# A change to a kernel

A Trainium2 kernel in Tile for eight cores. Each change is traced through the code before it is run; then its result is given, and at the end why.

## The inputs

From the reference program:

~~~python
kernel_name = 'mk_adaln_d1_jaxref_r8_25ebad'
~~~

The reference program's inputs, by name, type and shape, before any split over the cores:

~~~text
L0_attn_hidden_states: bfloat16 [8, 256, 256]
L0_attn_Wq: bfloat16 [256, 256]
L0_attn_Wk: bfloat16 [64, 256]
L0_attn_Wv: bfloat16 [64, 256]
L0_attn_Wo: bfloat16 [256, 256]
L0_ffn_gate_w: bfloat16 [16, 256]
L0_ffn_expert_bias: bfloat16 [16]
L0_ffn_w1: bfloat16 [16, 256, 176]
L0_ffn_w2: bfloat16 [16, 176, 256]
L0_ffn_w3: bfloat16 [16, 256, 176]
L0_ffn_sw1: bfloat16 [256, 352]
L0_ffn_sw2: bfloat16 [352, 256]
L0_ffn_sw3: bfloat16 [256, 352]
L0_c: bfloat16 [8, 256]
L0_wmod: bfloat16 [256, 1536]
~~~

## The kernel

This version passes the check below.

~~~python
import numpy as np
import ml_dtypes
import concourse.bass as bass
from concourse import mybir
from concourse.kernels.custom_comms.mesh import tile_mesh_allgather_device
BF = mybir.dt.bfloat16
F32 = mybir.dt.float32
AF = mybir.ActivationFunctionType
OP = mybir.AluOpType
AX = mybir.AxisListType
EIGHT = ("core_a", "core_b", "hbm")
def input_shard_spec():
    return {
        "L0_attn_hidden_states": (EIGHT, None, None),
        "L0_c": (EIGHT, None),
    }
def _rope_tables():
    inv = (1.0 / np.float32(1000000.0) ** (np.arange(0, 32, 2, dtype=np.float32) / np.float32(32))).astype(np.float32)
    fr = np.arange(256, dtype=np.float32)[:, None] * inv[None, :]
    cos = np.concatenate([np.cos(fr), np.cos(fr)], 1)
    sin = np.concatenate([-np.sin(fr), np.sin(fr)], 1)
    t = np.stack([cos, sin], 1).astype(np.float32)
    return np.ascontiguousarray(t.reshape(2, 128, 2, 32).transpose(1, 0, 2, 3).reshape(128, 128))
NEG = -30000.0
C_ID, C_MA, C_MB, C_B20, C_B21, C_L, C_F = range(7)
def _consts():
    c = np.zeros((128, 8, 128), np.float32)
    c[:, C_ID] = np.eye(128)
    r = np.arange(128) % 64
    w = np.arange(128)
    c[:, C_MA] = np.where(w[None] <= r[:, None], 0.0, NEG)
    c[:, C_MB] = np.where((w[None] >= r[:, None] + 1) & (w[None] <= r[:, None] + 64), 0.0, NEG)
    t = np.arange(128)
    b20 = np.zeros((128, 128))
    b20[t[64:], t[64:] - 64] = 1
    b20[:64, 0] = 1
    b21 = np.zeros((128, 128))
    b21[t[:64], t[:64] + 64] = 1
    b21[64:, 0] = 1
    c[:, C_B20] = b20
    c[:, C_B21] = b21
    c[:, C_L, 127] = 1
    c[:, C_F, 0] = 1
    c[:64, 7, :64] = np.eye(64)
    c[64:, 7, 64:] = np.eye(64) - np.kron(np.eye(2), np.full((32, 32), 1.0 / 32))
    return c.reshape(128, 8 * 128).astype(ml_dtypes.bfloat16)
def kernel(tc, ins, outs):
    nc = tc.nc
    out = outs[0]
    x_d = ins["L0_attn_hidden_states"]
    c_d = ins["L0_c"]
    V, S, G, T, SP = nc.vector, nc.scalar, nc.gpsimd, nc.tensor, nc.sync
    const_d = nc.inline_tensor(_consts(), name="k_consts")
    rope_d = nc.inline_tensor(_rope_tables(), name="k_rope")
    ET = mybir.EngineType
    with tc.sbuf_pool(name="sb", bufs=1) as sb, tc.psum_pool(name="ps", bufs=1) as pp:
        def bank(n, shape, dt=F32, name="bank"):
            return pp.tile(shape, dt, tag=f"b{n}", name=name)
        def t(shape, dt, name):
            return sb.tile(shape, dt, name=name, tag=name)
        with tc.manual_schedule(engines={ET.PE, ET.Activation, ET.DVE, ET.Pool, ET.SP}):
            _body(tc, nc, ins, out, t, bank, sb, const_d, rope_d)
def _body(tc, nc, ins, out, t, bank, sb, const_d, rope_d):
    x_d = ins["L0_attn_hidden_states"]
    c_d = ins["L0_c"]
    V, S, G, T, SP = nc.vector, nc.scalar, nc.gpsimd, nc.tensor, nc.sync
    S.preload_act_table_set("exp_and_others")
    x = t([128, 2, 256], BF, "x")
    SP.dma_start(out=x[:], in_=x_d[0].rearrange("(t p) f -> p t f", p=128))
    wmod = t([128, 2, 1536], BF, "wmod")
    wmod_v = ins["L0_wmod"][:, :].rearrange("(p j) f -> p j f", p=128)
    SP.dma_start(out=wmod[:, :, 0:512], in_=wmod_v[:, :, 0:512])
    con = t([128, 7, 128], BF, "con")
    conv = const_d[:, :].rearrange("p (a b) -> p a b", a=8)
    idt = t([128, 128], BF, "idt")
    S.dma_start(out=idt[:], in_=conv[:, 0])
    idn = idt[:]
    cT = t([128, 2], BF, "cT")
    G.dma_start(out=cT[:], in_=c_d[0].rearrange("(p j) -> p j", p=128))
    wq = t([128, 2, 256], BF, "wq")
    SP.dma_start(out=wq[:], in_=ins["L0_attn_Wq"][:, :].rearrange("(t p) f -> p t f", p=128))
    wkv = t([128, 256], BF, "wkv")
    S.dma_start(out=wkv[0:64, :], in_=ins["L0_attn_Wk"][:, :])
    S.dma_start(out=wkv[64:128, :], in_=ins["L0_attn_Wv"][:, :])
    cen = t([128, 128], BF, "cen")
    SP.dma_start(out=cen[:], in_=conv[:, 7])
    rope = t([128, 2, 2, 32], F32, "rope")
    SP.dma_start(out=rope[:], in_=rope_d[:, :].rearrange("p (a b c) -> p a b c", a=2, b=2))
    SP.dma_start(out=con[:], in_=conv[:, 0:7])
    SP.dma_start(out=wmod[:, :, 512:1536], in_=wmod_v[:, :, 512:1536])
    wo = t([128, 2, 256], BF, "wo")
    SP.dma_start(out=wo[:], in_=ins["L0_attn_Wo"][:, :].rearrange("(t p) f -> p t f", p=128))
    gw = t([16, 256], BF, "gw")
    SP.dma_start(out=gw[:], in_=ins["L0_ffn_gate_w"][:, :])
    eb = t([128, 16], BF, "eb")
    SP.dma_start(out=eb[:], in_=ins["L0_ffn_expert_bias"][:].unsqueeze(0).to_broadcast([128, 16]))
    sw13 = t([128, 2, 2, 352], BF, "sw13")
    SP.dma_start(out=sw13[:, 0], in_=ins["L0_ffn_sw1"][:, :].rearrange("(j p) f -> p j f", p=128))
    SP.dma_start(out=sw13[:, 1], in_=ins["L0_ffn_sw3"][:, :].rearrange("(j p) f -> p j f", p=128))
    w13 = t([128, 2, 2, 16, 176], BF, "w13")
    for m, nm_ in ((0, "L0_ffn_w1"), (1, "L0_ffn_w3")):
        v = ins[nm_][:, :, :].rearrange("e (j p) i -> j p e i", p=128)
        for j in range(2):
            SP.dma_start(out=w13[:, m, j], in_=v[j])
    sw2 = t([128, 3, 256], BF, "sw2")
    SP.dma_start(out=sw2[:, 0:2], in_=ins["L0_ffn_sw2"][0:256, :].rearrange("(t p) d -> p t d", p=128))
    SP.dma_start(out=sw2[0:96, 2], in_=ins["L0_ffn_sw2"][256:352, :])
    w2 = t([128, 22, 256], BF, "w2")
    w2v = ins["L0_ffn_w2"][:, :, :].rearrange("e i d -> (e i) d").rearrange("(p t) d -> p t d", p=128)
    SP.dma_start(out=w2[:], in_=w2v)
    vn = t([128, 2, 2, 33], BF, "vn")
    G.memset(vn[:, :, :, 32:33], 1.0)
    g3 = t([128, 25, 256], BF, "g3")
    G.memset(g3[96:128, 24], 0.0)
    cmp = t([128, 2, 4, 4], F32, "cmp")
    G.memset(cmp[:], 0.0)
    mhalf = t([128, 1], F32, "mhalf")
    G.memset(mhalf[:], -0.5)
    def rsqrt(dst, v):
        G.tensor_scalar(dst, v, 1e-5, None, OP.add)
        G.tensor_tensor(dst, dst, mhalf[:, 0:1], OP.pow)
    st = t([128, 2, 6], F32, "st")
    mv = t([128, 2, 2], F32, "mv")
    rs = t([128, 2], F32, "rs")
    xh = t([128, 2, 256], BF, "xh")
    th = t([128, 2], F32, "th")
    S.activation(th[:], cT[:], AF.Tanh, scale=0.5)
    ch = t([128, 2], F32, "ch")
    scf = t([128, 2], F32, "scf")
    sc = t([128, 3, 2], BF, "sc")
    res = t([128, 2, 2], F32, "res")
    for tt in range(2):
        V.bn_stats(st[:, tt], x[:, tt])
    for tt in range(2):
        V.bn_aggr(mv[:, tt], st[:, tt])
        rsqrt(rs[:, tt:tt + 1], mv[:, tt, 1:2])
    V.tensor_scalar(ch[:], cT[:], 0.5, None, OP.mult)
    V.scalar_tensor_tensor(scf[:], th[:], 1.0, ch[:], OP.add, OP.mult)
    V.tensor_copy(sc[:, 0], scf[:])
    for tt in range(2):
        V.tensor_scalar(xh[:, tt], x[:, tt], mv[:, tt, 0:1], rs[:, tt:tt + 1], OP.subtract, OP.mult)
    G.tensor_tensor(res[:, 0], scf[:], sc[:, 0], OP.subtract)
    G.tensor_copy(sc[:, 1], res[:, 0])
    G.tensor_tensor(res[:, 1], res[:, 0], sc[:, 1], OP.subtract)
    G.tensor_copy(sc[:, 2], res[:, 1])
    scb = t([128, 3, 2, 128], BF, "scb")
    G.tensor_copy(scb[:], sc[:].unsqueeze(3).to_broadcast([128, 3, 2, 128]))
    wqkvT = t([128, 2, 384], BF, "wqkvT")
    wps = bank(1, [128, 2, 256], BF, name="wT_ps")
    wps2 = bank(6, [128, 2, 128], name="wT2_ps")
    for j in range(2):
        for ot in range(2):
            T.transpose(wps[:, j, ot * 128:(ot + 1) * 128], wq[:, ot, j * 128:(j + 1) * 128], idn)
    S.copy(wqkvT[:, :, 0:256], wps[:])
    mps = bank(0, [128, 4], name="mod_ps")
    for n in range(4):
        for k in range(2):
            T.matmul(mps[:, n:n + 1], wmod[:, k, n * 128:(n + 1) * 128], sc[:, 0, k:k + 1], start=(k == 0), stop=(k == 1))
    hps = []
    for tt in range(2):
        ps = [bank(n, [128, 128], BF, name="hT_ps") for n in ((2, 7), (3, 1))[tt]]
        hps.append(ps)
        for j in range(2):
            T.transpose(ps[j][:], xh[:, tt, j * 128:(j + 1) * 128], idn)
    for j in range(2):
        T.matmul(wps2[:, j], wkv[:, j * 128:(j + 1) * 128], cen[:], start=True, stop=True)
    S.copy(wqkvT[:, :, 256:384], wps2[:])
    sa = t([128, 2], F32, "sa")
    ca1 = t([128, 2], F32, "ca1")
    V.tensor_copy(sa[:], mps[:, 0:2])
    V.tensor_scalar(ca1[:], mps[:, 2:4], 1.0, None, OP.add)
    hT = t([128, 2, 256], BF, "hT")
    for tt in range(2):
        S.activation(hT[:, 1, tt * 128:(tt + 1) * 128], hps[tt][1][:], AF.Identity, bias=sa[:, 1:2], scale=ca1[:, 1:2])
        V.tensor_scalar(hT[:, 0, tt * 128:(tt + 1) * 128], hps[tt][0][:], ca1[:, 0:1], sa[:, 0:1], OP.mult, OP.add)
    qps = []
    for tt in range(2):
        qp = bank(4 + tt, [128, 384], name="qkv_ps")
        qps.append(qp)
        for j in range(2):
            T.matmul(qp[:], hT[:, j, tt * 128:(tt + 1) * 128], wqkvT[:, j], start=(j == 0), stop=(j == 1))
    m2 = bank(6, [128, 2, 3], name="ga_ps")
    for j in range(2):
        for k in range(2):
            T.matmul(m2[:, j], wmod[:, k, 512 + j * 128: 512 + (j + 1) * 128], sc[:, :, k], start=(k == 0), stop=(k == 1))
    gas = t([128, 2], F32, "gas")
    gaf = t([128, 2], F32, "gaf")
    gb = t([128, 256], F32, "gb")
    def floor_mag(eng, dst, g, shape, name):
        ab = t(shape, F32, name + "_ab")
        eng.tensor_scalar(ab[:], g[:], 0.25, -0.25, OP.max, OP.add)
        sn = t(shape, F32, name + "_sn")
        eng.tensor_scalar(sn[:], g[:], -0.25, None, OP.min)
        eng.tensor_tensor(ab[:], ab[:], sn[:], OP.add)
        eng.tensor_scalar(sn[:], g[:], 0.0, 0.5, OP.is_ge, OP.mult)
        eng.tensor_tensor(dst[:], ab[:], sn[:], OP.add)
    sps = []
    for i in range(4):
        sp = bank(i, [128, 4, 128], name="s_ps")
        sps.append(sp)
        T.matmul(sp[:, 1:4], idn, con[:, C_MB].unsqueeze(1).to_broadcast([128, 3, 128]), start=True, stop=False, skip_group_check=True)
        T.matmul(sp[:, 0], idn, con[:, C_MA], start=False, stop=False, skip_group_check=True)
    gb_ps = bank(7, [128, 256], name="gb_ps")
    for n in range(6):
        T.matmul(gb_ps[:], scb[:, n // 2, n % 2], wmod[:, n % 2, 1280:1536], start=(n == 0), stop=(n == 5))
    m3 = bank(6, [128, 4], name="mod2_ps")
    for n in range(4):
        for k in range(2):
            base = 768 + n * 128
            T.matmul(m3[:, n:n + 1], wmod[:, k, base: base + 128], sc[:, 0, k:k + 1], start=(k == 0), stop=(k == 1))
    qf = t([128, 2, 12, 32], F32, "qf")
    sq = t([128, 2, 12, 32], F32, "sq")
    for tt in range(2):
        S.copy(qf[:, tt].rearrange("p h d -> p (h d)"), qps[tt][:])
    for tt in range(2):
        S.activation(sq[:, tt], qf[:, tt], AF.Square)
    gb0 = t([128, 256], F32, "gb0")
    S.preload_act_table_set("sqrt_and_others")
    S.copy(gb0[:], gb_ps[:])
    ra = t([128, 2, 10, 32], F32, "ra")
    rb = t([128, 2, 10, 32], F32, "rb")
    rr = t([128, 2, 10, 32], F32, "rr")
    s1 = t([128, 2, 10], F32, "s1")
    s2 = t([128, 2, 12], F32, "s2")
    mq = t([128, 2, 12], F32, "mq")
    G.memset(mq[:], 0.0)
    eps6 = t([128, 1], F32, "eps6")
    G.memset(eps6[:], 1e-6)
    sdq = t([128, 2, 12], F32, "sdq")
    var = t([128, 2, 12], F32, "var")
    rq = t([128, 2, 12], F32, "rq")
    nb = t([128, 2, 2], F32, "nb")
    qs = t([128, 2, 4, 128], BF, "qs")
    qkT = t([128, 4, 256], BF, "qkT")
    dga = t([128, 2, 128], BF, "dga")
    def rope_mul(eng, tt, a, e):
        n = e - a
        eng.tensor_tensor(ra[:, tt, a:e], qf[:, tt, a:e], rope[:, tt, 0].unsqueeze(1).to_broadcast([128, n, 32]), OP.mult)
        for z in range(2):
            eng.tensor_tensor(rb[:, tt, a:e, z * 16:(z + 1) * 16], qf[:, tt, a:e, (1 - z) * 16:(2 - z) * 16],
                              rope[:, tt, 1, z * 16:(z + 1) * 16].unsqueeze(1).to_broadcast([128, n, 16]), OP.mult)
    def rope_add(eng, tt, a, e):
        eng.tensor_tensor(rr[:, tt, a:e], ra[:, tt, a:e], rb[:, tt, a:e], OP.add)
    def stats(tt):
        V.tensor_reduce(s2[:, tt], sq[:, tt], AX.X, OP.add)
        V.tensor_reduce(s1[:, tt], rr[:, tt], AX.X, OP.add)
    def stats2(tt):
        V.scalar_tensor_tensor(mq[:, tt, 0:10], s1[:, tt], 1.0 / 1024, s1[:, tt], OP.mult, OP.mult)
    def stats3(tt):
        V.scalar_tensor_tensor(var[:, tt], s2[:, tt], 1.0 / 32, mq[:, tt], OP.mult, OP.subtract)
        S.activation(sdq[:, tt], var[:, tt], AF.Sqrt, bias=eps6[:])
    def stats4(tt):
        V.reciprocal(rq[:, tt], sdq[:, tt])
        G.tensor_tensor(nb[:, tt], s1[:, tt, 8:10], rq[:, tt, 8:10], OP.mult)
        G.tensor_scalar(nb[:, tt], nb[:, tt], -1.0 / 32, None, OP.mult)
        G.tensor_tensor(vn[:, tt, :, 0:32], qf[:, tt, 10:12], rq[:, tt, 10:12].unsqueeze(2).to_broadcast([128, 2, 32]), OP.mult)
    def qnorm(tt):
        V.tensor_tensor(qs[:, tt, 0:2].rearrange("p a (h d) -> p (a h) d", d=32), rr[:, tt, 0:8],
                        rq[:, tt, 0:8].unsqueeze(2).to_broadcast([128, 8, 32]), OP.mult)
    def knorm(tt):
        for a in range(2):
            S.activation(qs[:, tt, 2 + a].rearrange("p (r d) -> p r d", d=32), rr[:, tt, 8 + a].unsqueeze(1).to_broadcast([128, 4, 32]),
                         AF.Identity, bias=nb[:, tt, a:a + 1], scale=rq[:, tt, 8 + a:9 + a])
    def knorm1():
        for a in range(2):
            V.tensor_scalar(qs[:, 1, 2 + a].rearrange("p (r d) -> p r d", d=32), rr[:, 1, 8 + a].unsqueeze(1).to_broadcast([128, 4, 32]),
                            rq[:, 1, 8 + a:9 + a], nb[:, 1, a:a + 1], OP.mult, OP.add)
    def qktrans(tt):
        pt = bank(4 + tt, [128, 4, 128], BF, name="qkT_ps")
        for a in range(4):
            T.transpose(pt[:, a], qs[:, tt, a], idn)
        V.tensor_copy(qkT[:, :, tt * 128:(tt + 1) * 128], pt[:])
    woT = t([128, 2, 256], BF, "woT")
    gT = t([128, 2, 16], BF, "gT")
    vw_ps = bank(7, [128, 4, 66], name="vw_ps")
    B = {(0, 0): C_ID, (0, 1): C_L, (1, 0): C_ID, (1, 1): C_F, (2, 0): C_B20, (2, 1): C_B21, (3, 0): C_F, (3, 1): C_ID}
    vw = t([128, 4, 66], BF, "vw")
    def emit_vw():
        for b in range(4):
            for tt in range(2):
                T.matmul(vw_ps[:, b], con[:, B[b, tt]], vn[:, tt].rearrange("p h d -> p (h d)"), start=(tt == 0), stop=(tt == 1))
        S.copy(vw[:], vw_ps[:])
    scl = 256.0 / (np.sqrt(32.0) * 30.0)
    x2 = t([128, 2, 256], F32, "x2")
    st2 = t([128, 2, 6], F32, "st2")
    mv2 = t([128, 2, 2], F32, "mv2")
    rs2 = t([128, 2], F32, "rs2")
    sd2 = t([128, 2], F32, "sd2")
    eps5 = t([128, 1], F32, "eps5")
    G.memset(eps5[:], 1e-5)
    xh2 = t([128, 2, 2, 128], BF, "xh2")
    h2T = t([128, 2, 256], BF, "h2T")
    attT = t([128, 2, 256], BF, "attT")
    on = t([128, 4, 4, 32], BF, "on")
    ths, mxs, tms, prs, pTps, pTs, ops = ({} for _ in range(7))
    def scores(u):
        hf, i = divmod(u, 4)
        for b in (2 * hf, 2 * hf + 1):
            k0 = (0, 0, 64, 128)[b]
            for hh in range(2):
                T.matmul(sps[i][hh * 64:(hh + 1) * 64, b], qkT[32 * i:32 * i + 32, hh, 64 * b:64 * b + 64],
                         qkT[32 * i:32 * i + 32, 2 + hh, k0:k0 + 128], start=False, stop=True, skip_group_check=True,
                         tile_position=(32 * i, 64 * hh))
    def tanh(u):
        hf, i = divmod(u, 4)
        ths[u] = t([128, 2, 128], F32, f"th{u}")
        S.activation(ths[u][:], sps[i][:, 2 * hf:2 * hf + 2], AF.Tanh, scale=float(scl))
    def vmax(u):
        mxs[u] = t([128, 2], F32, f"mx{u}")
        V.tensor_reduce(mxs[u][:], ths[u][:], AX.X, OP.max)
    def vsub(u):
        tms[u] = t([128, 2, 128], F32, f"tm{u}")
        V.tensor_tensor(tms[u][:], ths[u][:], mxs[u][:].unsqueeze(2).to_broadcast([128, 2, 128]), OP.subtract)
    def exp(u):
        prs[u] = t([128, 2, 128], BF, f"pr{u}")
        S.activation(prs[u][:], tms[u][:], AF.Exp, scale=30.0)
    def ptrans(u):
        pTps[u] = bank(4 + u % 2, [128, 2, 128], BF, name="pT_ps")
        for b in range(2):
            T.transpose(pTps[u][:, b], prs[u][:, b], idn)
    def pcopy(u):
        pTs[u] = t([128, 2, 128], BF, f"pT{u}")
        S.copy(pTs[u][:], pTps[u][:])
    def pv(u):
        hf, i = divmod(u, 4)
        ops[u] = bank(6 + u % 2, [128, 2, 33], name="o_ps")
        for b in range(2):
            for hh in range(2):
                T.matmul(ops[u][hh * 64:(hh + 1) * 64, b], pTs[u][:, b, hh * 64:(hh + 1) * 64], vw[:, 2 * hf + b, 33 * hh:33 * hh + 33],
                         start=True, stop=True, tile_position=(0, 64 * hh))
    rcs = {}
    def orecip(u):
        rcs[u] = t([128, 2], F32, f"rc{u}")
        V.reciprocal(rcs[u][:], ops[u][:, :, 32])
    def omul(u):
        hf, i = divmod(u, 4)
        V.tensor_tensor(on[:, 2 * hf:2 * hf + 2, i], ops[u][:, :, 0:32], rcs[u][:].unsqueeze(2).to_broadcast([128, 2, 32]), OP.mult)
    def post1(tt):
        otp = bank(tt, [128, 2, 128], BF, name="oT_ps")
        for b in range(2):
            T.transpose(otp[:, b], on[:, 2 * tt + b].rearrange("p i d -> p (i d)"), idn)
        V.tensor_copy(attT[:, :, tt * 128:(tt + 1) * 128].rearrange("p h (b r) -> p b h r", b=2), otp[:].rearrange("p b (h r) -> p b h r", h=2))
    xps = []
    for tt in range(2):
        xps.append(None)
    def post2a(tt):
        xps[tt] = bank(2 + tt, [128, 256], name="wo_ps")
        T.matmul(xps[tt][:], idn, x[:, tt], start=True, stop=False)
    def post2(tt):
        for j in range(2):
            T.matmul(xps[tt][:], attT[:, j, tt * 128:(tt + 1) * 128], woT[:, j], start=False, stop=(j == 1))
        V.bn_stats(st2[:, tt], xps[tt][:])
        V.bn_aggr(mv2[:, tt], st2[:, tt])
    def post2b(tt):
        S.activation(sd2[:, tt:tt + 1], mv2[:, tt, 1:2], AF.Sqrt, bias=eps5[:])
        V.reciprocal(rs2[:, tt:tt + 1], sd2[:, tt:tt + 1])
    def post3a(tt):
        V.tensor_scalar(xh2[:, tt].rearrange("p j q -> p (j q)"), xps[tt][:], mv2[:, tt, 0:1], rs2[:, tt:tt + 1], OP.subtract, OP.mult)
    def post3b(tt):
        ps = [bank(((0, 1), (4, 5))[tt][j], [128, 128], BF, name="h2T_ps") for j in range(2)]
        for j in range(2):
            T.transpose(ps[j][:], xh2[:, tt, j], idn)
        V.tensor_scalar(h2T[:, 0, tt * 128:(tt + 1) * 128], ps[0][:], cb1[:, 0:1], sb_[:, 0:1], OP.mult, OP.add)
        S.activation(h2T[:, 1, tt * 128:(tt + 1) * 128], ps[1][:], AF.Identity, bias=sb_[:, 1:2], scale=cb1[:, 1:2])
    rope_mul(V, 0, 0, 8)
    rope_mul(G, 0, 8, 10)
    rope_add(V, 0, 0, 8)
    rope_add(G, 0, 8, 10)
    V.tensor_reduce(gas[:], m2[:], AX.X, OP.add)
    stats(0)
    rope_mul(G, 1, 8, 10)
    rope_add(G, 1, 8, 10)
    G.tensor_tensor(ra[:, 1, 0:8], qf[:, 1, 0:8], rope[:, 1, 0].unsqueeze(1).to_broadcast([128, 8, 32]), OP.mult)
    stats2(0)
    V.tensor_tensor(rb[:, 1, 0:8, 0:16], qf[:, 1, 0:8, 16:32], rope[:, 1, 1, 0:16].unsqueeze(1).to_broadcast([128, 8, 16]), OP.mult)
    stats3(0)
    V.tensor_tensor(rb[:, 1, 0:8, 16:32], qf[:, 1, 0:8, 0:16], rope[:, 1, 1, 16:32].unsqueeze(1).to_broadcast([128, 8, 16]), OP.mult)
    V.tensor_reduce(s2[:, 1], sq[:, 1], AX.X, OP.add)
    rope_add(V, 1, 0, 8)
    stats4(0)
    V.tensor_reduce(s1[:, 1], rr[:, 1], AX.X, OP.add)
    stats2(1)
    qnorm(0)
    knorm(0)
    stats3(1)
    S.preload_act_table_set("exp_and_others")
    qktrans(0)
    for u in range(4):
        scores(u)
    stats4(1)
    qnorm(1)
    knorm1()
    qktrans(1)
    sb_ = t([128, 2], F32, "sb_")
    cb1 = t([128, 2], F32, "cb1")
    V.tensor_copy(sb_[:], m3[:, 0:2])
    V.tensor_scalar(cb1[:], m3[:, 2:4], 1.0, None, OP.add)
    floor_mag(G, gaf, gas, [128, 2], "ga")
    for hb in range(2):
        G.tensor_scalar(dga[:, hb], idn, gaf[:, hb:hb + 1], None, OP.mult)
    floor_mag(G, gb, gb0, [128, 256], "gb")
    tanh(0)
    tanh(1)
    vmax(0)
    vmax(1)
    vsub(0)
    emit_vw()
    wops = bank(6, [128, 2, 256], name="woT_ps")
    for j in range(2):
        for hb in range(2):
            T.matmul(wops[:, j, hb * 128:(hb + 1) * 128], wo[:, hb, j * 128:(j + 1) * 128], dga[:, hb], start=True, stop=True)
    gps = bank(4, [128, 2, 16], BF, name="gT_ps")
    for j in range(2):
        T.transpose(gps[:, j], gw[:, j * 128:(j + 1) * 128], idn[0:16, 0:16])
    V.tensor_copy(gT[:], gps[:])
    exp(0)
    vsub(1)
    for k in range(2, 11):
        if k < 8:
            tanh(k)
        if k - 1 < 8:
            exp(k - 1)
        if k - 2 < 8:
            ptrans(k - 2)
            pcopy(k - 2)
        if k == 2:
            S.copy(woT[:], wops[:])
        if k < 8:
            vmax(k)
        if 0 <= k - 3 < 8:
            pv(k - 3)
            orecip(k - 3)
        if k < 8:
            vsub(k)
        if 0 <= k - 3 < 8:
            omul(k - 3)
        if 4 <= k + 2 < 8:
            scores(k + 2)
        if k == 7:
            post1(0)
        if k == 8:
            post2a(0)
            post2(0)
    S.preload_act_table_set("sqrt_and_others")
    post2a(1)
    post1(1)
    post2b(0)
    post3a(0)
    post2(1)
    post2b(1)
    S.preload_act_table_set("silu_and_others")
    post3b(0)
    post3a(1)
    post3b(1)
    for tt in range(2):
        S.copy(x2[:, tt], xps[tt][:])
    order = [22, 23, 24] + list(range(22))
    pairs = [order[i:i + 2] for i in range(0, 25, 2)]
    NP = len(pairs)
    def lhs(m, j, ft):
        if ft < 22:
            return w13[:, m, j].rearrange("p e (q t) -> p (e q) t", t=22)[:, :, ft]
        lo = (ft - 22) * 128
        return sw13[:, m, j, lo:min(lo + 128, 352)]
    cwB = t([128, 256], BF, "cwB")
    ph = {}
    def gemm1(p):
        a, b = bank(2 * (p % 3), [128, 2, 256], name="h1_ps"), bank(2 * (p % 3) + 1, [128, 2, 256], name="h3_ps")
        ph[p] = (a, b)
        for m in range(2):
            for q, ft in enumerate(pairs[p]):
                M = 96 if ft == 24 else 128
                for j in range(2):
                    T.matmul(ph[p][m][0:M, q], lhs(m, j, ft), h2T[:, j], start=(j == 0), stop=(j == 1))
    def act1(p):
        n = len(pairs[p])
        sl = sb.tile([128, 2, 256], BF, name="sl", tag="sl", bufs=3)
        a, b = ph[p]
        if 24 in pairs[p]:
            for q, ft in enumerate(pairs[p]):
                M = 96 if ft == 24 else 128
                S.activation(sl[0:M, q], a[0:M, q], AF.Silu)
                V.tensor_tensor(g3[0:M, ft], sl[0:M, q], b[0:M, q], OP.mult)
        else:
            f0 = pairs[p][0]
            S.activation(sl[:, 0:n], a[:, 0:n], AF.Silu)
            V.tensor_tensor(g3[:, f0:f0 + n], sl[:, 0:n], b[:, 0:n], OP.mult)
    def cwmul(p):
        for q, ft in enumerate(pairs[p]):
            if ft < 22:
                (G if q and p < NP - 3 else V).tensor_tensor(g3[:, ft], g3[:, ft], cwB[:], OP.mult)
    yps = [None, None]
    cnt = [0, 0]
    def gemm2(p, tt):
        if yps[tt] is None:
            yps[tt] = bank(6 + tt, [128, 256], name="y_ps")
        for ft in pairs[p]:
            M = 96 if ft == 24 else 128
            rhs = w2[:, ft] if ft < 22 else sw2[0:M, ft - 22]
            T.matmul(yps[tt][:], g3[0:M, ft, tt * 128:(tt + 1) * 128], rhs, start=(cnt[tt] == 0), stop=(cnt[tt] == 24))
            cnt[tt] += 1
    lg = bank(6, [128, 2, 16], name="lg_ps")
    for tt in range(2):
        for j in range(2):
            T.matmul(lg[:, tt], h2T[:, j, tt * 128:(tt + 1) * 128], gT[:, j], start=(j == 0), stop=(j == 1))
    tg = t([128, 2, 16], F32, "tg")
    S.activation(tg[:], lg[:], AF.Tanh, scale=0.5)
    gemm1(0)
    gemm1(1)
    gemm1(2)
    sg = t([128, 2, 16], F32, "sg")
    V.tensor_scalar(sg[:], tg[:], 0.5, 0.5, OP.mult, OP.add)
    sbi = t([128, 2, 16], F32, "sbi")
    V.tensor_tensor(sbi[:], sg[:], eb[:].unsqueeze(1).to_broadcast([128, 2, 16]), OP.add)
    gs = t([128, 2, 4], F32, "gs")
    V.tensor_reduce(gs[:], sbi[:].rearrange("p t (g e) -> p t g e", g=4), AX.X, OP.max)
    for g in range(4):
        if g > 0:
            V.tensor_tensor(cmp[:, :, g, 0:g], gs[:, :, 0:g], gs[:, :, g:g + 1].to_broadcast([128, 2, g]), OP.is_ge)
        if g < 3:
            V.tensor_tensor(cmp[:, :, g, g + 1:4], gs[:, :, g + 1:4], gs[:, :, g:g + 1].to_broadcast([128, 2, 3 - g]), OP.is_gt)
    rk = t([128, 2, 4], F32, "rk")
    V.tensor_reduce(rk[:], cmp[:], AX.X, OP.add)
    ng = t([128, 2, 4], F32, "ng")
    V.tensor_scalar(ng[:], rk[:], 1.5, -1e30, OP.is_ge, OP.mult)
    ms = t([128, 2, 16], F32, "ms")
    V.tensor_tensor(ms[:].rearrange("p t (g e) -> p t g e", g=4), sbi[:].rearrange("p t (g e) -> p t g e", g=4),
                    ng[:].unsqueeze(3).to_broadcast([128, 2, 4, 4]), OP.add)
    act1(0)
    gemm1(3)
    m8 = t([128, 2, 8], F32, "m8")
    sel = t([128, 2, 16], F32, "sel")
    for tt in range(2):
        V.max(m8[:, tt], ms[:, tt])
        V.tensor_scalar(sel[:, tt], ms[:, tt], m8[:, tt, 3:4], None, OP.is_ge)
    wu = t([128, 2, 16], F32, "wu")
    V.tensor_tensor(wu[:], sel[:], sg[:], OP.mult)
    act1(1)
    gemm1(4)
    gemm2(0, 0)
    ws = t([128, 2], F32, "ws")
    V.tensor_reduce(ws[:], wu[:], AX.X, OP.add)
    wr = t([128, 2], F32, "wr")
    V.reciprocal(wr[:], ws[:])
    cwx = t([128, 2, 16, 8], BF, "cwx")
    for tt in range(2):
        V.tensor_scalar(cwx[:, tt], wu[:, tt].unsqueeze(2).to_broadcast([128, 16, 8]), wr[:, tt:tt + 1], None, OP.mult)
    act1(2)
    gemm1(5)
    cw_ps = bank(7, [128, 256], name="cw_ps")
    for tt in range(2):
        T.matmul(cw_ps[:, tt * 128:(tt + 1) * 128], cwx[:, tt].rearrange("p e r -> p (e r)"), idn, start=True, stop=True)
    V.tensor_copy(cwB[:], cw_ps[:])
    for p in range(1, 3):
        cwmul(p)
    act1(3)
    act1(4)
    for p in range(6, NP):
        gemm1(p)
        act1(p - 1)
        if p - 3 >= 3:
            cwmul(p - 3)
        gemm2(p - 5, 0)
    act1(NP - 1)
    for p in range(NP - 3, NP):
        cwmul(p)
    for p in range(NP - 5, NP):
        gemm2(p, 0)
    for tt in range(2):
        if tt == 1:
            for p in range(NP):
                gemm2(p, 1)
        yg = t([128, 256], F32, f"yg{tt}")
        V.tensor_tensor(yg[:], yps[tt][:], gb[:], OP.mult)
        mine = t([128, 256], BF, f"mine{tt}")
        V.tensor_tensor(mine[:], yg[:], x2[:, tt], OP.add)
        every = t([128, 8, 256], BF, f"every{tt}")
        tile_mesh_allgather_device(tc, every[:], mine[:], "R p f -> S p R f", replica_groups=[list(range(8))])
        SP.dma_start(out=out[:, tt * 128:(tt + 1) * 128, :].rearrange("r p f -> p r f"), in_=every[:])
~~~

## The check

Each version is built for the chip and then run in the instruction-level simulator with its race detector on. The run must end, and the outputs must be finite and agree with the reference within bounds. A version can fail by a data race, a semaphore race, a deadlock, NaN or inf, wrong values, a read of memory that it has not written, or a refusal by the build. The simulator fills memory that was never written with NaN and refuses most reads of bytes that still belong to an earlier tile. Tile gives a tile its slot at its first write; tiles of one tag take their slots in the order in which the code first writes them, while other ready work may be reordered; a deadlock over slots is found when the kernel is built. The race detector takes semaphore waits and drains, with what follows from them, as order. Queue order serves between TensorE's matmuls and transposes, except in the row-tile case below; on another engine it does not order a compute instruction's write after an earlier compute instruction's read, whatever the distance. It also counts as data races, when nothing orders them, two engines on one PSUM bank and 32-partition quadrant, reads included; two matmuls from different row tiles of one tiling mode into one bank and quadrant; and two Pool instructions in which different Q7 cores both read or both write the same 16 partitions, the cores being counted from each operand's start partition. A wait on an engine's compute instruction covers its earlier compute instructions. Most reads of SBUF or PSUM bytes last written under another tensor's name are refused, padding included.

## Change 1, to the kernel above

~~~diff
--- before.py
+++ after.py
@@ -362,6 +362,12 @@
             T.transpose(ps[j][:], xh2[:, tt, j], idn)
         V.tensor_scalar(h2T[:, 0, tt * 128:(tt + 1) * 128], ps[0][:], cb1[:, 0:1], sb_[:, 0:1], OP.mult, OP.add)
         S.activation(h2T[:, 1, tt * 128:(tt + 1) * 128], ps[1][:], AF.Identity, bias=sb_[:, 1:2], scale=cb1[:, 1:2])
+    wz = t([128, 512], BF, "wz")
+    G.memset(wz[:], 0.0)
+    def warm(n):
+        ps = bank(7, [128, 512], name="warm_ps")
+        for _ in range(n):
+            T.matmul(ps[:], wz[:, 0:128], wz[:], start=True, stop=True)
     rope_mul(V, 0, 0, 8)
     rope_mul(G, 0, 8, 10)
     rope_add(V, 0, 0, 8)
@@ -447,13 +453,13 @@
     post2b(0)
     post3a(0)
     post2(1)
+    post3b(0)
     post2b(1)
     S.preload_act_table_set("silu_and_others")
-    post3b(0)
     post3a(1)
+    warm(4)
     post3b(1)
-    for tt in range(2):
-        S.copy(x2[:, tt], xps[tt][:])
+    warm(1)
     order = [22, 23, 24] + list(range(22))
     pairs = [order[i:i + 2] for i in range(0, 25, 2)]
     NP = len(pairs)
@@ -472,23 +478,28 @@
                 M = 96 if ft == 24 else 128
                 for j in range(2):
                     T.matmul(ph[p][m][0:M, q], lhs(m, j, ft), h2T[:, j], start=(j == 0), stop=(j == 1))
+    sls, h3s = {}, {}
     def act1(p):
         n = len(pairs[p])
-        sl = sb.tile([128, 2, 256], BF, name="sl", tag="sl", bufs=3)
+        sls[p] = sb.tile([128, 2, 256], BF, name="sl", tag="sl", bufs=6)
+        h3s[p] = sb.tile([128, 2, 256], BF, name="h3s", tag="h3s", bufs=6)
         a, b = ph[p]
+        for (M, q0, q1) in segs(p):
+            S.activation(sls[p][0:M, q0:q1], a[0:M, q0:q1], AF.Silu)
+        for (M, q0, q1) in segs(p):
+            S.copy(h3s[p][0:M, q0:q1], b[0:M, q0:q1])
+    def segs(p):
         if 24 in pairs[p]:
-            for q, ft in enumerate(pairs[p]):
-                M = 96 if ft == 24 else 128
-                S.activation(sl[0:M, q], a[0:M, q], AF.Silu)
-                V.tensor_tensor(g3[0:M, ft], sl[0:M, q], b[0:M, q], OP.mult)
-        else:
-            f0 = pairs[p][0]
-            S.activation(sl[:, 0:n], a[:, 0:n], AF.Silu)
-            V.tensor_tensor(g3[:, f0:f0 + n], sl[:, 0:n], b[:, 0:n], OP.mult)
+            return [(96 if ft == 24 else 128, q, q + 1) for q, ft in enumerate(pairs[p])]
+        return [(128, 0, len(pairs[p]))]
+    def prod(p):
+        for (M, q0, q1) in segs(p):
+            f0 = pairs[p][q0]
+            V.tensor_tensor(g3[0:M, f0:f0 + q1 - q0], sls[p][0:M, q0:q1], h3s[p][0:M, q0:q1], OP.mult)
     def cwmul(p):
         for q, ft in enumerate(pairs[p]):
             if ft < 22:
-                (G if q and p < NP - 3 else V).tensor_tensor(g3[:, ft], g3[:, ft], cwB[:], OP.mult)
+                V.tensor_tensor(g3[:, ft], g3[:, ft], cwB[:], OP.mult)
     yps = [None, None]
     cnt = [0, 0]
     def gemm2(p, tt):
@@ -505,9 +516,9 @@
             T.matmul(lg[:, tt], h2T[:, j, tt * 128:(tt + 1) * 128], gT[:, j], start=(j == 0), stop=(j == 1))
     tg = t([128, 2, 16], F32, "tg")
     S.activation(tg[:], lg[:], AF.Tanh, scale=0.5)
-    gemm1(0)
-    gemm1(1)
-    gemm1(2)
+    for p in range(4):
+        gemm1(p)
+        act1(p)
     sg = t([128, 2, 16], F32, "sg")
     V.tensor_scalar(sg[:], tg[:], 0.5, 0.5, OP.mult, OP.add)
     sbi = t([128, 2, 16], F32, "sbi")
@@ -526,8 +537,6 @@
     ms = t([128, 2, 16], F32, "ms")
     V.tensor_tensor(ms[:].rearrange("p t (g e) -> p t g e", g=4), sbi[:].rearrange("p t (g e) -> p t g e", g=4),
                     ng[:].unsqueeze(3).to_broadcast([128, 2, 4, 4]), OP.add)
-    act1(0)
-    gemm1(3)
     m8 = t([128, 2, 8], F32, "m8")
     sel = t([128, 2, 16], F32, "sel")
     for tt in range(2):
@@ -535,9 +544,6 @@
         V.tensor_scalar(sel[:, tt], ms[:, tt], m8[:, tt, 3:4], None, OP.is_ge)
     wu = t([128, 2, 16], F32, "wu")
     V.tensor_tensor(wu[:], sel[:], sg[:], OP.mult)
-    act1(1)
-    gemm1(4)
-    gemm2(0, 0)
     ws = t([128, 2], F32, "ws")
     V.tensor_reduce(ws[:], wu[:], AX.X, OP.add)
     wr = t([128, 2], F32, "wr")
@@ -545,24 +551,22 @@
     cwx = t([128, 2, 16, 8], BF, "cwx")
     for tt in range(2):
         V.tensor_scalar(cwx[:, tt], wu[:, tt].unsqueeze(2).to_broadcast([128, 16, 8]), wr[:, tt:tt + 1], None, OP.mult)
-    act1(2)
-    gemm1(5)
     cw_ps = bank(7, [128, 256], name="cw_ps")
     for tt in range(2):
         T.matmul(cw_ps[:, tt * 128:(tt + 1) * 128], cwx[:, tt].rearrange("p e r -> p (e r)"), idn, start=True, stop=True)
+    prod(0)
     V.tensor_copy(cwB[:], cw_ps[:])
-    for p in range(1, 3):
-        cwmul(p)
-    act1(3)
-    act1(4)
-    for p in range(6, NP):
+    for tt in range(2):
+        S.copy(x2[:, tt], xps[tt][:])
+    for p in range(4, NP):
         gemm1(p)
-        act1(p - 1)
-        if p - 3 >= 3:
-            cwmul(p - 3)
-        gemm2(p - 5, 0)
-    act1(NP - 1)
+        act1(p)
+        if p >= 5:
+            gemm2(p - 5, 0)
+        prod(p - 3)
+        cwmul(p - 3)
     for p in range(NP - 3, NP):
+        prod(p)
         cwmul(p)
     for p in range(NP - 5, NP):
         gemm2(p, 0)
~~~

### Trace

1. Hunks in order.
- Hunk 1: adds `wz` (BF [128, 512], 1024 bytes per partition), a Pool memset of it, and `warm(n)`, which takes tag `b7` as `warm_ps` and issues n matmuls.
- Hunk 2: `post3b(0)` moves ahead of `post2b(1)`; `warm(4)` and `warm(1)` surround `post3b(1)`; the two `S.copy(x2[:, tt], xps[tt][:])` leave this place.
- Hunk 3: `sl` goes from 3 to 6 slots, new tag `h3s` with 6 slots; `act1` becomes Silu plus an ACT copy of the h3 bank; the product moves to `prod`; `cwmul` is wholly on Vector.
- Hunk 4: `gemm1(0..2)` becomes four rounds of `gemm1(p)`, `act1(p)`.
- Hunks 5 and 6: the interleaved `act1(0..2)`, `gemm1(3..5)`, `gemm2(0, 0)` go.
- Hunk 7: `prod(0)` before the `cwB` copy, the x2 copies reappear after it, and the main loop runs p = 4..12 with `gemm1`, `act1`, `gemm2(p-5)`, `prod(p-3)`, `cwmul(p-3)`; the tail adds `prod(p)`.

2. Warm matmuls. Stationary `wz[:, 0:128]`, moving `wz[:]` of 512 columns, output 512 fp32, which is one 2 KiB bank. `G.memset(wz[:], 0.0)` writes all the bytes read. Tag `b7` before it is `ops[7]` (6 + 7 % 2 = 7), last read by `omul(7)` at k = 10, ahead of `warm(4)`. The next `b7` tiles are the second `warm_ps`, `cw_ps`, then `y_ps` for tt = 1. No reader of a warm tile exists, so its release hangs on TensorE alone. Nothing fails here.

3. `post3b(0)` moved up. It reads `xh2[:, 0]`, written by `post3a(0)` earlier, and `cb1`, `sb_`, written long before. Its banks are 0 and 1; the tiles before are `oT_ps` of `post1(0)` and `post1(1)`, each read by the `attT` Vector copy, and `post1(1)` stands before it. TensorE order there: `post2(1)`, then the transposes of `xh2[:, 0]`, which need Vector work that precedes `post2(1)`'s `bn_stats`. On ACT its Identity runs ahead of the Sqrt of `post2b(1)`; results do not depend on that. Closed.

4. `sl` and `h3s` slots. Rounds p = 0..3 take slots 0..3, p = 4 and 5 take 4 and 5, p = 6 reuses slot 0, last read by `prod(0)`, written before the loop. p = 7 reuses slot 1, read by `prod(1)` at trip p = 4. p = 12 reuses the slot of p = 6, read by `prod(6)` at trip 9. Six slots suffice in this order.

5. Shapes in `segs`. Pair 0 is [22, 23]: one segment (128, 0, 2), g3 columns 22..23. Pair 1 is [24, 0]: (96, 0, 1) into g3[0:96, 24] and (128, 1, 2) into g3[:, 0]. Pair 12 is [21]: (128, 0, 1). `prod` reads only what `act1` wrote. Both its inputs are SBUF bf16 starting at partition 0, legal for Vector; `act1`'s copy reads PSUM on ACT and writes SBUF, legal. `segs` is defined after `act1` but before its first call. Partial product first, gate later: `gemm2(0)` at p = 5 uses `prod(0)`; `gemm2(7)` at p = 12 uses `prod(7)` and `cwmul(7)` from trip 10; the tail does 8..12 after `prod(10..12)`. Values are in order.

6. Who holds banks 2 and 3 when `gemm1(1)` starts? `xps[tt] = bank(2 + tt, [128, 256], name="wo_ps")` gives `xps[0]` tag `b2` and `xps[1]` tag `b3`, one slot each (`bufs=1`). Their readers are `bn_stats` in `post2`, `post3a`, and `S.copy(x2[:, tt], xps[tt][:])`. Before the change the last of these stood directly ahead of `gemm1`; now it stands after the `cwB` copy, so after four rounds of `gemm1`/`act1`.

7. `gemm1(p)` takes `bank(2 * (p % 3), ...)` and `bank(2 * (p % 3) + 1, ...)`. p = 0: tags b0 and b1, last held by `h2T_ps` of `post3b(0)`, already read in code order. p = 1: tags b2 and b3. The first matmul of `gemm1(1)` into `b2` needs the release of `xps[0]`, which depends on every accessor of that tile, the late x2 copy included; `b3` likewise needs `xps[1]`'s.

8. Can the x2 copy run first? It only needs `xps`, complete after `post2`. But it sits on ACT, and the body is inside `tc.manual_schedule(engines={ET.PE, ET.Activation, ET.DVE, ET.Pool, ET.SP})`, which names Activation. The kernel places every ACT copy by hand (for instance `S.copy(woT[:], wops[:])` at k == 2, before `pv(0)` takes b6 at k = 3), consistent with written order being the queue order. In that order ACT has: `tg` tanh, `act1(0)`, then `act1(1)`, whose Silu reads `ph[1]` in b2, then `act1(2)`, `act1(3)`, then the x2 copies.

9. The circle: `gemm1(1)` on TensorE waits for the slot b2 held by `xps[0]`; `xps[0]` is freed only after its x2 copy; that copy stands behind `act1(1)` on ACT; `act1(1)` waits for `gemm1(1)`. Nothing in it depends on timing. Only a scheduler free to hoist the copy on ACT would break it, and the manual schedule speaks against that.

10. A second link points the same way: TensorE also has `cw_ps` behind `gemm1(1)`, and `V.tensor_copy(cwB[:], cw_ps[:])` behind it, so nothing downstream can free the bank.

11. Could it show as a stale read instead? Release depends on all accessors of the tile, so the new tile does not get the slot early; the copy is not left reading `h1_ps` bytes. The wait stays unsatisfied rather than turning into overwritten data.

12. Remaining places: `yps[0]` takes b6 after `lg`, read by the `tg` tanh; `y_ps` for tt = 1 takes b7 after the `cwB` copy. Moving `cwmul` to Vector drops a cross-engine wait only. SBUF growth is about 10 KiB, small.

13. Weighing: the slot cycle over b2/b3 between `gemm1(1)`, `act1(1)` and the x2 copies comes first and holds on every schedule that keeps ACT's written order; no other fault was found. The forecast is a deadlock found while the kernel is built, with a residual chance that ACT's copy is hoisted and the version passes.

Verdict before the run: it deadlocks (chance of passing: 6 in 100).

### Result

The version deadlocked.

~~~text
concourse.bass_interp.DeadlockException: Deadlock detected!
Tile h1_ps_662 (needed by I-664, InstMatmult from kernel.py::480) is waiting for a slot of tag 'b2' of pool 'ps' (bufs=1); all of that tag's slots are held by wo_ps_576.
If the tiles on a line above must be live at the same time, raise bufs= for their tag or give some of them another tag.
Core 0, ins I-665, InstMatmult from kernel.py::480 deadlocked waiting for instruction I-664, InstMatmult from kernel.py::480 to start in instruction I-665
Core 0, ins I-666, InstMatmult from kernel.py::480 deadlocked waiting for instruction I-665, InstMatmult from kernel.py::480 to start in instruction I-666
Core 0, ins I-674, InstActivation from kernel.py::488 deadlocked waiting for instruction I-665, InstMatmult from kernels/tile_ow
~~~

## Trying a fix

Steps 6 to 9 found it: `h1_ps_662` is the `b2` tile of `gemm1(1)`, `wo_ps_576` is `xps[0]`, and the late x2 copies keep its slot. A repair must write both copies before `gemm1(1)`; after `gemm1(0)` keeps them behind the first product.

~~~diff
--- before.py
+++ after.py
@@ -519,4 +519,7 @@
     for p in range(4):
         gemm1(p)
+        if p == 0:
+            for tt in range(2):
+                S.copy(x2[:, tt], xps[tt][:])
         act1(p)
     sg = t([128, 2, 16], F32, "sg")
@@ -557,6 +560,4 @@
     prod(0)
     V.tensor_copy(cwB[:], cw_ps[:])
-    for tt in range(2):
-        S.copy(x2[:, tt], xps[tt][:])
     for p in range(4, NP):
         gemm1(p)
~~~

Both copies now precede `act1(0)` on ACT and need only finished `wo_ps` tiles, so `b2` and `b3` free before `gemm1(1)`. `gemm1(0)` uses `b0` and `b1`, so nothing waits in a circle. No tile or byte is added. The later `sl` and `h3s` reuse, `b7` with its unread warm tiles and the Vector order were recounted and close; a fault hidden behind the deadlock remains the main risk. Chance of passing: 91 in 100.

The patched version passed the check.

The run confirms that the deadlock is gone and that no hidden fault fails the check; the patched version was not run on a chip. The patch cures the circle and gives up only the copies' late place. "A repair must write both copies before `gemm1(1)`" is too strong: the circle asks only that ACT reach them before `act1(1)`'s Silu. Nor does the place after `gemm1(0)` keep the copies behind it: they are on ACT and `gemm1(0)` is on TensorE, so directly ahead of the loop gives both engines the same written order.

## Why change 1 failed

The deciding rule comes from the code: pool `ps` has `bufs=1`, so the next tile of a tag waits until every accessor of the last one has finished, and under `tc.manual_schedule` ACT keeps its written order. The slot wait in the message agrees with it.

Before the change both x2 copies stood ahead of `gemm1(0)` and of every `act1`, so ACT could always reach them.

On a chip. The build stops while the instructions are being ordered, so no program exists and nothing reaches a chip.

The trace in hindsight. Steps 6 to 9 decided it, and hold but for the clause of step 6 named below.

False steps:
- Step 1, "Hunks 5 and 6: the interleaved `act1(0..2)`, `gemm1(3..5)`": those two hunks remove `act1(0)`, `gemm1(3)`, `act1(1)`, `gemm1(4)` and `gemm2(0, 0)`; `act1(2)` and `gemm1(5)` go in hunk 7.
- Step 6, "stood directly ahead of `gemm1`": the `lg` matmuls and the `tg` tanh stood between.
- Step 10, "A second link points the same way": this is no link of the circle. The `cwB` copy is on Vector and feeds nothing that the ACT copies of `x2` need; what `b2` still lacks is the copy of `xps[0]`.

Step 8 inferred from `tc.manual_schedule` that ACT keeps its written order; the result agrees. The trace named no second fault, and the patched version passed with the rest of the change in place.

To carry over. When a change moves a reader of a tile, find the later tile that needs its slot: with one slot, the next tile first written on that tag. Where engines keep their written order, check that the moved reader does not stand behind an instruction that needs that later tile, directly or through other instructions.
